# Two-layer vision transformer tower with mixture-of-experts and ternary feed-forward

A Trainium2 kernel in raw Bass, and a series of changes to it. Each change is traced through the code, then its result is given.

The kernel takes 32 images in eleven groups of three (111 tokens a group) through patch embedding, an attention layer with eight experts, and an attention layer with a ternary-weight feed-forward. Each engine runs its own program: `stage_a(0)` prepares the weights and starts group 0, `both(a, b)` overlaps layer 0 of one group with layer 1 of the group before it, and `stage_b` finishes the last group. The eight PSUM banks form two rings, three for `A_SLOTS` and five for `B_SLOTS`; `claim` makes the tensor engine wait until the previous filling of a bank is drained. Counting semaphores (`full`, `drained`, `w_in`, `part_hi`, `part_lo`, `wround`, `wq_ready` and others) order producers and consumers across the queues. The raw weights are staged in shared buffers such as `space1` and `space2`, so some loads wait on `part_lo` before they start.

## The inputs

The reference program's inputs, by name, type and shape:

~~~text
x: float32 [32, 3, 96, 96]
L0_tok_W: float32 [256, 768]
L0_tok_b: float32 [256]
L0_tok_cls_token: float32 [1, 1, 256]
L0_tok_pos_embedding: float32 [1, 37, 256]
L0_attn_q_heads: float32 [256, 256]
L0_attn_k_heads: float32 [256, 256]
L0_attn_v_heads: float32 [256, 256]
L0_attn_output_proj: float32 [256, 256]
L0_ffn_Wr: float32 [8, 256]
L0_ffn_We: float32 [8, 256, 256]
L1_attn_w_q: float32 [16, 64, 256]
L1_attn_w_k: float32 [16, 64, 256]
L1_attn_w_v: float32 [16, 64, 256]
L1_attn_w_o: float32 [1024, 256]
L1_ffn_w_gate: float32 [1024, 256]
L1_ffn_w_up: float32 [1024, 256]
L1_ffn_w_down: float32 [256, 1024]
~~~

## The kernel

This version passes the check below. Parts that the changes do not touch are left out, as marked.

~~~python
from contextlib import ExitStack
import numpy as np
import concourse.bass as bass
from concourse import mybir
F32 = mybir.dt.float32
F32R = mybir.dt.float32r
BF16 = mybir.dt.bfloat16
U32 = mybir.dt.uint32
ALU = mybir.AluOpType
ACT = mybir.ActivationFunctionType
AX = mybir.AxisListType
B, SIDE, PATCH, CH = 32, 96, 16, 3
PER_SIDE = SIDE // PATCH
S = PER_SIDE * PER_SIDE + 1
D = 256
PD = CH * PATCH * PATCH
IMG = 3
GT = IMG * S
NG = -(-B // IMG)
KP = PD // 128
KD = D // 128
H = 16
QUADS = 4
D0 = D // H
D1 = 64
W1 = H * D1
KO = W1 // 128
E = 8
CAP = int(S * 2 / E * 1.5) + 1
FF = 1024
KF = FF // 128
EPS = 1e-5
MASKED = -1e30
ROUND = 1.5 * 2.0 ** 23
def fillings(kind, numbers, ahead=0):
    return [(kind, u, ahead) for u in numbers]
A_SLOTS = (fillings("s0", (2, 3)) + fillings("p0", range(QUADS)) + fillings("o0", (0,)) + fillings("t0", (0,))
           + fillings("y0", (0,)) + fillings("h1t", (0,)) + fillings("tok", (0,), 1) + fillings("logit", (0,))
           + fillings("moe", (0,)) + fillings("place", (0,)) + fillings("moe", (1, 2, 3)) + fillings("qk0", (0,), 1)
           + fillings("v0", (0,), 1) + fillings("s0", (0, 1), 1))
B_SLOTS = (fillings("qk1", (3,)) + fillings("v1", (0,)) + fillings("s1", range(QUADS)) + fillings("v1", (1,))
           + fillings("p1", range(QUADS)) + fillings("o1", (0, 1)) + fillings("t1", (0,))
           + fillings("o1", (2, 3)) + fillings("y1", (0,)) + fillings("t1", (1,)) + fillings("xqt", (0,)) + fillings("gu", range(4)) + fillings("h2t", (0,), 1)
           + fillings("qk1", (0, 1), 1) + fillings("hqt", range(2)) + fillings("qk1", (2,), 1) + fillings("down", (0,)))
A_BANKS, B_BANKS = 3, 5
assert len(A_SLOTS) % A_BANKS == 0 and len(B_SLOTS) % B_BANKS == 0
KINDS = list(dict.fromkeys(k for k, _, _ in A_SLOTS + B_SLOTS))
FILLS = {k: [x for x, _, _ in A_SLOTS + B_SLOTS].count(k) for k in KINDS}
def vit_tower(nc, xp, consts, pos, cls, tokb, tokw, qk0w, v0w, o0w, wr, we, qk1w, v1w, o1w, wg, wu, wd, out):
    ctx = ExitStack()
    with ctx:
        def sb(name, shape, dt=F32):
            return ctx.enter_context(nc.sbuf_tensor(name, shape, dt))
        def sem(name):
            return ctx.enter_context(nc.semaphore(name))
# ... lines 56 to 141 left out
        up_raw = space1[:, 0:2048]
        down_raw = space1[:, 2048:4096]
        nmax1 = sb("nmax1", [GT, H])
        rsum1 = sb("rsum1", [GT, H])
# ... lines 146 to 153 left out
        xstep = sb("xstep", [GT, 1])
        xstep2 = sb("xstep2", [GT, 1])
        hstep = sb("hstep", [GT, 1])
        space2 = sb("space2", [128, 4096])
        relu = space2[0:GT, 0:1024].rearrange("p (u n) -> p u n", u=2)
        hid = space2[0:GT, 1024:2048].rearrange("p (u n) -> p u n", u=2)
        hidr = space2[0:GT, 2048:3072]
        hq = space2[0:GT, 3072:3584].bitcast(BF16)
        xr = space2[0:GT, 3584:3840]
        z2 = space2[0:GT, 3840:4096]
        o1w_raw = space2[:, 0:2048]
        gate_raw = space2[:, 2048:4096]
        ff_raw = (gate_raw, up_raw, down_raw)
        xq = sb("xq", [GT, D], BF16)
        xqt = sb("xqt", [128, KD, GT], BF16)
        hmax = sb("hmax", [GT, 2])
        hmax0 = sb("hmax0", [GT, 1])
        hsize = sb("hsize", [GT, 1])
        hscale = sb("hscale", [GT, 1])
        ystep = sb("ystep", [GT, 1])
        hqt = sb("hqt", [128, KF, GT], BF16)
        res = sb("res", [GT, D])
        stats = sb("stats", [GT, 4, 6])
        mv = sb("mv", [GT, 4, 2])
        lnv = sb("lnv", [GT, 4])
        rstd = sb("rstd", [GT, 4])
        banks = [ctx.enter_context(nc.psum_tensor(f"bank{i}", [128, 512], F32)) for i in range(8)]
        full = {k: sem("full_" + k) for k in KINDS}
        drained = {k: sem("drained_" + k) for k in KINDS if k not in ("s0", "s1", "y0", "gu")}
        w_in = {k: sem("in_" + k) for k in
                ["const", "tok", "l0", "wr", "we", "qk1", "v1", "o1", "gate", "up", "down"]}
        part_hi, part_lo = sem("part_hi"), sem("part_lo")
        h1t_parts, h2t_parts, t1_hi = sem("h1t_parts"), sem("h2t_parts"), sem("t1_hi")
        x_ready = sem("x_ready")
        out_done = sem("out_done")
        posb_sum = sem("posb_sum")
        tables_ready = sem("tables_ready")
        wabs_ready, wmean_ready = sem("wabs_ready"), sem("wmean_ready")
        winv_ready, gu_sq_ready, gu_size_ready = sem("winv_ready"), sem("gu_sq_ready"), sem("gu_size_ready")
        wclip, wround, wq_ready = sem("wclip"), sem("wround"), sem("wq_ready")
        wsum_full = sem("wsum_full")
        nmax_ready = [sem("nmax0_ready"), sem("nmax1_ready")]
        shifted = [sem("shifted0"), sem("shifted1")]
        probs = [sem("probs0"), sem("probs1")]
        rsum_ready = [sem("rsum0_ready"), sem("rsum1_ready")]
        ln_stats = [sem(f"ln_stats{i}") for i in range(4)]
        ln_var = [sem(f"ln_var{i}") for i in range(4)]
        ln_log = [sem(f"ln_log{i}") for i in range(4)]
        ln_rstd = [sem(f"ln_rstd{i}") for i in range(4)]
# ... lines 203 to 216 left out
        def bank_of(stage, kind, u=0):
            slots, n, base = (A_SLOTS, A_BANKS, 0) if stage == "A" else (B_SLOTS, B_BANKS, A_BANKS)
            return banks[base + [x[:2] for x in slots].index((kind, u)) % n]
        def drained_when(kind, u, g):
# ... lines 221 to 229 left out
        def claim(pe, stage, kind, u, g):
            slots, n = (A_SLOTS, A_BANKS) if stage == "A" else (B_SLOTS, B_BANKS)
            at = [x[:2] for x in slots].index((kind, u))
            turn = g - slots[at][2]
            while True:
                at -= n
                if at < 0:
                    at, turn = at + len(slots), turn - 1
                k, v, ahead = slots[at]
                if not isinstance(g, int):
                    pe.wait_ge(*drained_when(k, v, turn + ahead))
                elif turn + ahead >= NG:
                    continue
                elif turn + ahead >= 0:
                    pe.wait_ge(*drained_when(k, v, turn + ahead))
                return bank_of(stage, kind, u)
# ... lines 246 to 249 left out
        def _(sp):
            sp.dma_start(cst[:, :], consts).then_inc(w_in["const"], 16)
            sp.dma_start(pos_t[:, :, :], pos).then_inc(w_in["const"], 16)
            sp.dma_start(cls_t[:, :], cls).then_inc(w_in["const"], 16)
            sp.dma_start(tokb_t[:, :], tokb).then_inc(w_in["const"], 16)
            sp.dma_start(tokw_t[:, :, :], tokw).then_inc(w_in["tok"], 16)
            sp.dma_start(x_in[:, :, :], xp[0]).then_inc(x_ready, 16)
            sp.dma_start(qk0w_t[:, :, :], qk0w).then_inc(w_in["l0"], 16)
            sp.dma_start(v0w_t[:, :, :], v0w).then_inc(w_in["l0"], 16)
            sp.dma_start(o0w_t[:, :, :], o0w).then_inc(w_in["l0"], 16)
            sp.dma_start(wr_t[:, :, :], wr).then_inc(w_in["wr"], 16)
            sp.dma_start(we_raw, we).then_inc(w_in["we"], 16)
            sp.wait_ge(full["tok"], 1)
            sp.dma_start(x_in[:, :, :], xp[1]).then_inc(x_ready, 16)
            sp.dma_start(gate_raw, wg).then_inc(w_in["gate"], 16)
            sp.dma_start(v1w_raw, v1w).then_inc(w_in["v1"], 16)
            sp.dma_start(o1w_raw, o1w).then_inc(w_in["o1"], 16)
            sp.dma_start(qk1w_t[:, :, :], qk1w).then_inc(w_in["qk1"], 16)
            sp.wait_ge(part_lo, 2)
            sp.dma_start(up_raw, wu).then_inc(w_in["up"], 16)
            sp.wait_ge(part_lo, 4)
            sp.dma_start(down_raw, wd).then_inc(w_in["down"], 16)
            def store(g):
                sp.wait_ge(out_ready, g + 1)
                sp.dma_start(out[g], res[:, :]).then_inc(out_done, 16)
            with sp.Fori(1, NG - 1) as g:
                sp.wait_ge(full["tok"], g + 1)
                sp.dma_start(x_in[:, :, :], xp[g + 1]).then_inc(x_ready, 16)
                store(g - 1)
            store(NG - 2)
            store(NG - 1)
            sp.wait_ge(out_done, 16 * NG)
        @block.tensor
        def _(pe):
            def mm(o, l, r, first=True, last=True):
                return nc.tensor.matmul(o, l, r, start=first, stop=last)
            def mm_parts(o, l_hi, l_lo, r_hi, r_lo, first, last):
                mm(o, l_hi, r_hi, first, False)
                mm(o, l_hi, r_lo, False, False)
                return mm(o, l_lo, r_hi, False, last)
            def embed(g, halves=(0, 1)):
                if halves[0] == 0:
                    claim(pe, "A", "tok", 0, g)
                    pe.wait_ge(x_ready, 16 * g + 16)
                ps = bank_of("A", "tok")
                for m in halves:
                    for k in range(KP):
                        last = mm(ps[:, m * GT:(m + 1) * GT], tokw_t[:, k, m * 128:(m + 1) * 128], x_in[:, k, :],
                                  k == 0, k == KP - 1)
                if halves[-1] == KD - 1:
                    last.then_inc(full["tok"], 1)
            def project0(g, blocks=range(4)):
                if blocks[0] == 0:
                    claim(pe, "A", "qk0", 0, g)
                    pe.wait_ge(drained["tok"], g + 1)
                ps = bank_of("A", "qk0")
                for m in blocks:
                    for k in range(KD):
                        last = mm(ps[:, m * GT:(m + 1) * GT], qk0w_t[:, k, m * 128:(m + 1) * 128], h0t[:, k, :],
                                  k == 0, k == KD - 1)
                if blocks[-1] == 3:
                    last.then_inc(full["qk0"], 1)
            def values0(g):
                ps = claim(pe, "A", "v0", 0, g)
                for k in range(KD):
                    last = mm(ps[0:GT, 0:D], h0t[:, k, :], v0w_t[:, k, :], k == 0, k == KD - 1)
                last.then_inc(full["v0"], 1)
            def mask(ps):
                mm(ps[0:GT, 0:4 * GT], ident_b[0:GT, 0:GT], mask_b[:, :, :], True, False)
            def scores0(g, j):
                ps = claim(pe, "A", "s0", j, g)
                if j == 0:
                    pe.wait_ge(drained["qk0"], g + 1)
                mask(ps)
                for i in range(4):
                    r = slice(32 * j, 32 * j + 32)
                    last = mm(ps[0:GT, i * GT:(i + 1) * GT], q0[r, i % 2, i // 2, :], k0[r, i // 2, :], False, i == 3)
                last.then_inc(full["s0"], 1)
            def flip_probs(g, layer, j):
                ps = claim(pe, "AB"[layer], f"p{layer}", j, g)
                pe.wait_ge(probs[layer], QUADS * g + j + 1)
                src = (p0, p1)[layer]
                for i in range(4):
                    last = nc.tensor.transpose(ps[0:GT, i * GT:(i + 1) * GT], src[:, 4 * j + i, :], ident[0:GT, 0:GT])
                last.then_inc(full[f"p{layer}"], 1)
            def mix0(g, j):
                if j == 0:
                    claim(pe, "A", "o0", 0, g)
                    pe.wait_ge(drained["v0"], g + 1)
                ps = bank_of("A", "o0")
                pe.wait_ge(drained["p0"], QUADS * g + j + 1)
                for h in range(4 * j, 4 * j + 4):
                    last = mm(ps[0:GT, h * (D0 + 1):(h + 1) * (D0 + 1)], p0t[:, h, :], v0[:, h, :])
                if j == QUADS - 1:
                    last.then_inc(full["o0"], 1)
            def out0_flip(g):
                ps = claim(pe, "A", "t0", 0, g)
                pe.wait_ge(drained["o0"], g + 1)
                for k in range(KD):
                    last = nc.tensor.transpose(ps[:, k * GT:(k + 1) * GT], o0[:, k * 128:(k + 1) * 128], ident[0:GT, 0:GT])
                last.then_inc(full["t0"], 1)
            def out0(g):
                ps = claim(pe, "A", "y0", 0, g)
                pe.wait_ge(drained["t0"], g + 1)
                for k in range(KD):
                    mm(ps[0:GT, 0:D], o0t[:, k, :], o0w_t[:, k, :], k == 0, False)
                for k in range(KD):
                    last = mm(ps[0:GT, k * 128:(k + 1) * 128], h0t[:, k, :], ident, False, k == KD - 1)
                last.then_inc(full["y0"], 1)
            def h1_flip(g):
                ps = claim(pe, "A", "h1t", 0, g)
                pe.wait_ge(h1_ready, g + 1)
                for k in range(KD):
                    last = nc.tensor.transpose(ps[:, k * GT:(k + 1) * GT], h1[:, k * 128:(k + 1) * 128], ident[0:GT, 0:GT])
                last.then_inc(full["h1t"], 1)
            def route(g):
                ps = claim(pe, "A", "logit", 0, g)
                pe.wait_ge(drained["h1t"], g + 1)
                for k in range(KD):
                    last = mm(ps[0:GT, 0:E], h1t[:, k, :], wr_t[:, k, :], k == 0, k == KD - 1)
                last.then_inc(full["logit"], 1)
            def experts(g, u):
# ... lines 372 to 375 left out
                for k in range(KD):
                    last = mm_parts(ps[0:GT, :], h1t_hi[:, k, :], h1t_lo[:, k, :], we_hi[:, k, c], we_lo[:, k, c],
                                    k == 0, k == KD - 1)
                last.then_inc(full["moe"], 1)
            def places(g):
                ps = claim(pe, "A", "place", 0, g)
                pe.wait_ge(chosen_ready, g + 1)
                mm(ps[0:GT, 0:E], before_b[:, :], chosen[:, :]).then_inc(full["place"], 1)
            def h2_flip(g):
                ps = claim(pe, "B", "h2t", 0, g)
                pe.wait_ge(h2_ready, g + 1)
                for k in range(KD):
                    last = nc.tensor.transpose(ps[:, k * GT:(k + 1) * GT], h2[:, k * 128:(k + 1) * 128], ident[0:GT, 0:GT])
                last.then_inc(full["h2t"], 1)
            def project1(g, u):
                ps = claim(pe, "B", "qk1", u, g)
                if u == 0:
                    pe.wait_ge(drained["h2t"], g + 1)
                for m in range(4):
                    for k in range(KD):
                        c = (4 * u + m) * 128
                        last = mm(ps[:, m * GT:(m + 1) * GT], qk1w_t[:, k, c:c + 128], h2t[:, k, :], k == 0, k == KD - 1)
                last.then_inc(full["qk1"], 1)
            def values1(g, u):
                ps = claim(pe, "B", "v1", u, g)
# ... lines 401 to 403 left out
                for k in range(KD):
                    last = mm_parts(ps[0:GT, :], h2t_hi[:, k, :], h2t_lo[:, k, :], v1w_hi[:, k, c], v1w_lo[:, k, c],
                                    k == 0, k == KD - 1)
                last.then_inc(full["v1"], 1)
            def scores1(g, j):
                ps = claim(pe, "B", "s1", j, g)
                pe.wait_ge(drained["qk1"], 4 * g + 2 * (j // 2) + 2)
                mask(ps)
                r = slice(64 * (j % 2), 64 * (j % 2) + 64)
# ... lines 413 to 416 left out
            def mix1(g, j):
                ps = claim(pe, "B", "o1", j, g)
                if j == 0:
                    pe.wait_ge(drained["v1"], 2 * g + 2)
                pe.wait_ge(drained["p1"], QUADS * g + j + 1)
                for i in range(4):
# ... lines 423 to 425 left out
            def out1_flip(g, u):
                ps = claim(pe, "B", "t1", u, g)
                pe.wait_ge(drained["o1"], QUADS * g + 2 * u + 2)
                for i in range(4):
                    c = (4 * u + i) * 128
                    last = nc.tensor.transpose(ps[:, i * GT:(i + 1) * GT], o1[:, c:c + 128], ident[0:GT, 0:GT])
                last.then_inc(full["t1"], 1)
            def out1(g, half):
                ps = claim(pe, "B", "y1", 0, g) if half == 0 else bank_of("B", "y1")
                pe.wait_ge(drained["t1"], 2 * g + half + 1)
                for k in range(4 * half, 4 * half + 4):
                    last = mm_parts(ps[0:GT, 0:D], o1t_hi[:, k, :], o1t_lo[:, k, :], o1w_hi[:, k, :], o1w_lo[:, k, :],
                                    k == 0, k == KO - 1)
                if half:
                    last.then_inc(full["y1"], 1)
            def xq_flip(g):
                ps = claim(pe, "B", "xqt", 0, g)[:, :].bitcast(BF16)
                pe.wait_ge(xq_ready, g + 1)
                for k in range(KD):
                    last = nc.tensor.transpose(ps[:, k * 112:k * 112 + GT], xq[:, k * 128:(k + 1) * 128], ident_b[0:GT, 0:GT])
                last.then_inc(full["xqt"], 1)
            def gate_up(g, u):
                ps = claim(pe, "B", "gu", u, g)
                if u == 0:
                    pe.wait_ge(drained["xqt"], g + 1)
                    pe.wait_ge(wq_ready, 3)
                w = (gate_q, up_q)[u % 2]
                for k in range(KD):
                    last = mm(ps[0:GT, :], xqt[:, k, :], w[:, k, (u // 2) * 512:(u // 2) * 512 + 512], k == 0, k == KD - 1)
                last.then_inc(full["gu"], 1)
            def hq_flip(g, u):
                ps = claim(pe, "B", "hqt", u, g)[:, :].bitcast(BF16)
                pe.wait_ge(hq_ready, 2 * g + u + 1)
                for i in range(4):
                    c = (4 * u + i) * 128
                    last = nc.tensor.transpose(ps[:, i * 112:i * 112 + GT], hq[:, c:c + 128], ident_b[0:GT, 0:GT])
                last.then_inc(full["hqt"], 1)
            def down(g):
                ps = claim(pe, "B", "down", 0, g)
                pe.wait_ge(drained["hqt"], 2 * g + 2)
                for k in range(KF):
                    last = mm(ps[0:GT, 0:D], hqt[:, k, :], down_q[:, k, :], k == 0, k == KF - 1)
                last.then_inc(full["down"], 1)
            def sum_sizes():
                pe.wait_ge(wabs_ready, 3)
                mm(bank_of("B", "s1")[:, 0:3], ones[:, :], wabs[:, :]).then_inc(wsum_full, 1)
            def stage_a(g):
                embed(g)
                pe.wait_ge(w_in["l0"], 48)
                project0(g)
                values0(g)
                pe.wait_ge(tables_ready, 6)
                for j in range(QUADS):
                    scores0(g, j)
                for j in range(QUADS):
                    flip_probs(g, 0, j)
                for j in range(QUADS):
                    mix0(g, j)
                out0_flip(g)
                out0(g)
                sum_sizes()
                h1_flip(g)
                embed(g + 1)
                pe.wait_ge(w_in["wr"], 16)
                route(g)
                pe.wait_ge(part_lo, 4)
                experts(g, 0)
                places(g)
                experts(g, 1)
                experts(g, 2)
                experts(g, 3)
                project0(g + 1)
                values0(g + 1)
                scores0(g + 1, 0)
                scores0(g + 1, 1)
                h2_flip(g)
                pe.wait_ge(w_in["qk1"], 16)
                for u in range(3):
                    project1(g, u)
            def stage_b(g):
# ... lines 506 to 508 left out
                    scores1(g, j)
                values1(g, 1)
                for j in range(QUADS):
                    flip_probs(g, 1, j)
                mix1(g, 0)
                mix1(g, 1)
                out1_flip(g, 0)
                mix1(g, 2)
                mix1(g, 3)
                out1(g, 0)
                out1_flip(g, 1)
                out1(g, 1)
                xq_flip(g)
                for u in range(4):
                    gate_up(g, u)
                for u in range(2):
                    hq_flip(g, u)
                down(g)
            def both(a, b, more=True):
                scores0(a, 2)
                scores0(a, 3)
                project1(b, 3)
                flip_probs(a, 0, 0)
                values1(b, 0)
                flip_probs(a, 0, 1)
                for j in range(QUADS):
                    scores1(b, j)
                    if j < 2:
                        flip_probs(a, 0, 2 + j)
                    if j == 3:
                        values1(b, 1)
                    mix0(a, j)
                for j in range(QUADS):
                    flip_probs(b, 1, j)
                out0_flip(a)
                mix1(b, 0)
                mix1(b, 1)
                out0(a)
                out1_flip(b, 0)
                mix1(b, 2)
                mix1(b, 3)
                out1(b, 0)
                out1_flip(b, 1)
                h1_flip(a)
                if more:
                    embed(a + 1, (0,))
                route(a)
                if more:
                    embed(a + 1, (1,))
                experts(a, 0)
                places(a)
                out1(b, 1)
                experts(a, 1)
                experts(a, 2)
                experts(a, 3)
                if more:
                    project0(a + 1, (0, 1))
                xq_flip(b)
                if more:
                    project0(a + 1, (2, 3))
                for u in range(4):
                    gate_up(b, u)
                if more:
                    values0(a + 1)
                    scores0(a + 1, 0)
                h2_flip(a)
                if more:
                    scores0(a + 1, 1)
                project1(a, 0)
                project1(a, 1)
                hq_flip(b, 0)
                hq_flip(b, 1)
                project1(a, 2)
                down(b)
            pe.wait_ge(w_in["const"], 64)
            pe.wait_ge(w_in["tok"], 16)
            stage_a(0)
            pe.wait_ge(part_lo, 6)
            pe.wait_ge(wmean_ready, 1)
            both(1, 0)
            with pe.Fori(2, NG - 1) as g:
                both(g, g - 1)
            both(NG - 1, NG - 2, more=False)
            stage_b(NG - 1)
        @block.scalar
        def _(act):
            def copy(o, i, scale=1.0):
# ... lines 596 to 604 left out
            def keep_v0(g):
                act.wait_ge(full["v0"], g + 1)
                ps = bank_of("A", "v0")
                copy(v0[:, :, 0:D0], ps[0:GT, 0:D].rearrange("p (h d) -> p h d", h=H)).then_inc(drained["v0"], 1)
            def exponentials(g, layer, j):
                act.wait_ge(shifted[layer], QUADS * g + j + 1)
                p = (p0, p1)[layer][:, 4 * j:4 * j + 4, :]
                nc.scalar.activation(p, p, ACT.Exp).then_inc(probs[layer], 1)
            def keep_flipped(g, layer, j):
                act.wait_ge(full[f"p{layer}"], QUADS * g + j + 1)
                ps = bank_of("AB"[layer], f"p{layer}", j)
                copy((p0t, p1t)[layer][:, 4 * j:4 * j + 4, :], rows(ps, 4)[0:GT]).then_inc(drained[f"p{layer}"], 1)
            def keep_o0t(g):
                act.wait_ge(full["t0"], g + 1)
                copy(o0t[:, :, :], rows(bank_of("A", "t0"), KD)).then_inc(drained["t0"], 1)
            def keep_qk1(g, u):
                act.wait_ge(full["qk1"], 4 * g + u + 1)
                ps = rows(bank_of("B", "qk1", u), 4)
                dst = (q1, k1)[u % 2][:, 4 * (u // 2):4 * (u // 2) + 4, :]
                copy(dst, ps, D1 ** -0.5 if u % 2 == 0 else 1.0).then_inc(drained["qk1"], 1)
            def keep_v1(g, u):
                act.wait_ge(full["v1"], 2 * g + u + 1)
                ps = bank_of("B", "v1", u)
                copy(v1[:, 8 * u:8 * u + 8, 0:D1], ps[0:GT, :].rearrange("p (h d) -> p h d", h=8)).then_inc(drained["v1"], 1)
            def keep_flipped_rows(g, stage, kind, dst, hi):
                act.wait_ge(full[kind], g + 1)
                ps = rows(bank_of(stage, kind), KD)
                copy(dst, ps)
                copy(hi, ps).then_inc(drained[kind], 1)
# ... lines 634 to 636 left out
            def weight_hi(w_hi, raw, c):
                copy(w_hi[:, c], raw[:, c]).then_inc(part_hi, 1)
            def gap_exp(g):
                act.wait_ge(gap_ready, g + 1)
                nc.scalar.activation(egap[:, :], gap[:, :], ACT.Exp).then_inc(egap_ready, 1)
# ... lines 642 to 659 left out
            def keep_hqt(g, u):
                act.wait_ge(full["hqt"], 2 * g + u + 1)
                ps = bank_of("B", "hqt", u)[:, :].bitcast(BF16)[:, 0:4 * 112].rearrange("p (k t) -> p k t", k=4)
                copy(hqt[:, 4 * u:4 * u + 4, :], ps[:, :, 0:GT]).then_inc(drained["hqt"], 1)
            def ternary_round(i):
                act.wait_ge(winv_ready, 1)
                nc.scalar.activation(ff_raw[i], ff_raw[i], ACT.Identity, scale=winv[:, i:i + 1], bias=magic_t[:, :]).then_inc(wround, 1)
            def stage_a(g):
                keep_qk0(g)
                keep_v0(g)
                act.wait_ge(w_in["we"], 16)
                for j in range(QUADS):
                    weight_hi(we_part[0], we_raw, slice(1024 * j, 1024 * j + 1024))
                    exponentials(g, 0, j)
                for j in range(QUADS):
                    keep_flipped(g, 0, j)
                act.wait_ge(w_in["v1"], 16)
                weight_hi(v1w_part[0], v1w_raw, slice(0, 2048))
                act.wait_ge(w_in["o1"], 16)
                weight_hi(o1w_part[0], o1w_raw, slice(0, 2048))
                keep_o0t(g)
                ternary_round(0)
                keep_flipped_rows(g, "A", "h1t", h1t[:, :, :], h1t_hi[:, :, :])
                ternary_round(1)
                gap_exp(g)
                ternary_round(2)
                keep_qk0(g + 1)
                keep_v0(g + 1)
                keep_flipped_rows(g, "B", "h2t", h2t[:, :, :], h2t_hi[:, :, :])
                act.wait_ge(part_lo, 5)
                for u in range(3):
                    keep_qk1(g, u)
                exponentials(g + 1, 0, 0)
                exponentials(g + 1, 0, 1)
            def stage_b(g):
                keep_qk1(g, 3)
                keep_v1(g, 0)
                for j in range(QUADS):
                    exponentials(g, 1, j)
                keep_v1(g, 1)
                for j in range(QUADS):
# ... lines 701 to 710 left out
            def both(a, b, more=True):
                exponentials(a, 0, 2)
                keep_qk1(b, 3)
                keep_flipped(a, 0, 0)
# ... lines 715 to 744 left out
                if more:
                    exponentials(a + 1, 0, 0)
                    exponentials(a + 1, 0, 1)
            act.wait_ge(w_in["const"], 64)
            act.wait_ge(tables_ready, 6)
            stage_a(0)
# ... lines 751 to 756 left out
        def _(dve):
            def keep_h0t(g):
                dve.wait_ge(full["tok"], g + 1)
                ps = bank_of("A", "tok")[:, 0:KD * GT].rearrange("p (k i s) -> p k i s", k=KD, i=IMG)
                for k in range(KD):
                    last = nc.vector.tensor_tensor(h0t[:, k, :].rearrange("p (i s) -> p i s", i=IMG), ps[:, k],
                                                   pos_t[:, k:k + 1, :].to_broadcast([128, IMG, S]), ALU.add)
                last.then_inc(drained["tok"], 1)
            def shift(g, layer, j):
                dve.wait_ge(full[f"s{layer}"], QUADS * g + j + 1)
# ... lines 767 to 773 left out
                dve.wait_ge(shifted[layer], QUADS * g + j + 1)
            def normalise(g, layer, j, heads, width, dst):
                kind = f"o{layer}"
                per = FILLS[kind]
                dve.wait_ge(full[kind], per * g + j + 1)
                ps = bank_of("AB"[layer], kind, j)[0:GT, 0:heads * (width + 1)].rearrange("p (h d) -> p h d", h=heads)
                rs = (rsum0, rsum1)[layer][:, heads * j:heads * (j + 1)]
                nc.vector.reciprocal(rs, ps[:, :, width]).then_inc(rsum_ready[layer], 1)
                dve.wait_ge(rsum_ready[layer], per * g + j + 1)
                nc.vector.tensor_tensor(dst.rearrange("p (h d) -> p h d", h=heads), ps[:, :, 0:width],
                                        rs.unsqueeze(2).to_broadcast([GT, heads, width]), ALU.mult).then_inc(drained[kind], 1)
# ... lines 785 to 798 left out
            def weight_lo(number, parts, raw, c):
                dve.wait_ge(part_hi, number)
                nc.vector.tensor_tensor(parts[1][:, c], raw[:, c], parts[0][:, c].bitcast(F32), ALU.subtract).then_inc(part_lo, 1)
            def norm0_front(g):
                dve.wait_ge(full["y0"], g + 1)
                variance(g, 0, bank_of("A", "y0")[0:GT, 0:D])
            def norm0_back(g):
                standardise(g, 0, h1[:, :], bank_of("A", "y0")[0:GT, 0:D]).then_inc(h1_ready, 1)
            def choose(g):
                dve.wait_ge(full["logit"], g + 1)
                dve.nop(nofuse=True)
                lg = bank_of("A", "logit")[0:GT, 0:E]
                nc.vector.max(top[:, :], lg).then_inc(top_ready, 1)
                dve.wait_ge(top_ready, g + 1)
                dve.nop(nofuse=True)
                nc.vector.max_index(top_at[:, :], top[:, :], lg).then_inc(drained["logit"], 1)
                nc.vector.tensor_tensor(gap[:, :], top[:, 1:2], top[:, 0:1], ALU.subtract).then_inc(gap_ready, 1)
                dve.wait_ge(drained["logit"], g + 1)
                nc.vector.tensor_copy(top_atf[:, :], top_at[:, 0:2]).then_inc(atf_ready, 1)
                dve.wait_ge(atf_ready, g + 1)
                nc.vector.tensor_scalar(first[:, :], iota, top_atf[:, 0:1], None, ALU.is_equal).then_inc(onehot_ready, 1)
                nc.vector.tensor_scalar(second[:, :], iota, top_atf[:, 1:2], None, ALU.is_equal).then_inc(onehot_ready, 1)
                dve.wait_ge(onehot_ready, 2 * g + 2)
                nc.vector.tensor_tensor(chosen[:, :], first[:, :], second[:, :], ALU.add).then_inc(chosen_ready, 1)
            def gate_sum(g):
                dve.wait_ge(egap_ready, g + 1)
                nc.vector.tensor_scalar(esum[:, :], egap[:, :], 1.0, None, ALU.add).then_inc(esum_ready, 1)
                nc.vector.scalar_tensor_tensor(gate1[:, :], second[:, :], egap[:, :], first[:, :], ALU.mult, ALU.add).then_inc(gate1_ready, 1)
# ... lines 827 to 838 left out
            def add_experts(g, u):
                dve.wait_ge(full["moe"], 4 * g + u + 1)
                if u == 0:
                    dve.wait_ge(drained["place"], g + 1)
                ps = bank_of("A", "moe", u)
                for i in range(2):
                    e = 2 * u + i
                    if e > 0:
                        dve.wait_ge(drained["moe"], E * g + e)
                    nc.vector.scalar_tensor_tensor(acc[:, :], ps[0:GT, i * D:(i + 1) * D], gates[:, e:e + 1],
                                                   (h1 if e == 0 else acc)[:, :], ALU.mult, ALU.add).then_inc(drained["moe"], 1)
            def norm1_front(g):
                dve.wait_ge(drained["moe"], E * g + E)
                variance(g, 1, acc[:, :])
            def norm1_back(g):
# ... lines 854 to 912 left out
                dve.wait_ge(drained["down"], g + 1)
                variance(g, 3, z2[:, :])
                if later(g):
                    dve.wait_ge(out_done, 16 * g)
                standardise(g, 3, res[:, :], z2[:, :]).then_inc(out_ready, 1)
            def stage_a(g):
                keep_h0t(g)
                for j in range(QUADS):
                    shift(g, 0, j)
                    weight_lo(j + 1, we_part, we_raw, slice(1024 * j, 1024 * j + 1024))
                ternary_sum(0, "gate")
                ternary_sum(1, "up")
                ternary_sum(2, "down")
                normalise(g, 0, 0, H, D0, o0[:, :])
                weight_lo(5, v1w_part, v1w_raw, slice(0, 2048))
                norm0_front(g)
                ternary_sizes()
                norm0_back(g)
                weight_lo(6, o1w_part, o1w_raw, slice(0, 2048))
                ternary_keep(0)
                choose(g)
                gate_sum(g)
                gate_share(g)
                gate_softmax(g)
                keep_h0t(g + 1)
                gate_keep(g)
                for u in range(4):
                    add_experts(g, u)
                norm1_front(g)
                norm1_back(g)
                ternary_keep(1)
                shift(g + 1, 0, 0)
                shift(g + 1, 0, 1)
                ternary_keep(2)
            def stage_b(g):
                for j in range(QUADS):
                    shift(g, 1, j)
                for j in range(2):
                    normalise(g, 1, j, 4, D1, o1[:, 256 * j:256 * j + 256])
                o1t_low(g, 0)
                for j in range(2, QUADS):
                    normalise(g, 1, j, 4, D1, o1[:, 256 * j:256 * j + 256])
                o1t_low(g, 1)
                norm2_front(g)
# ... lines 957 to 1019 left out
            def ternary_sum(i, name):
                dve.wait_ge(w_in[name], 16)
                nc.vector.tensor_reduce(wabs[:, i:i + 1], ff_raw[i], AX.X, ALU.add, apply_absolute_value=True).then_inc(wabs_ready, 1)
            def ternary_sizes():
                dve.wait_ge(wsum_full, 1)
                nc.vector.tensor_scalar(wmean[:, :], bank_of("B", "s1")[:, 0:3], 1.0 / (D * FF), EPS, ALU.mult, ALU.max).then_inc(wmean_ready, 1)
                dve.wait_ge(wmean_ready, 1)
                nc.vector.reciprocal(winv[:, :], wmean[:, :]).then_inc(winv_ready, 1)
                nc.vector.tensor_tensor(gu_sq[:, :], wmean[:, 0:1], wmean[:, 0:1], ALU.mult).then_inc(gu_sq_ready, 1)
                dve.wait_ge(gu_sq_ready, 1)
                nc.vector.tensor_tensor(gu_size[:, :], gu_sq[:, :], wmean[:, 1:2], ALU.mult).then_inc(gu_size_ready, 1)
            def ternary_keep(i):
                dve.wait_ge(wround, i + 1)
                nc.vector.tensor_scalar(ff_raw[i], ff_raw[i], ROUND + 1.0, ROUND - 1.0, ALU.min, ALU.max).then_inc(wclip, 1)
                dve.wait_ge(wclip, i + 1)
                nc.vector.tensor_scalar(wq[:, i, :], ff_raw[i], ROUND, None, ALU.subtract).then_inc(wq_ready, 1)
            dve.wait_ge(w_in["const"], 64)
            for k in range(KD):
                nc.vector.tensor_scalar(pos_t[:, k, 1:S], pos_t[:, k, 1:S], tokb_t[:, k:k + 1], None, ALU.add).then_inc(posb_sum, 1)
                nc.vector.tensor_scalar(pos_t[:, k, 0:1], pos_t[:, k, 0:1], cls_t[:, k:k + 1], None, ALU.add).then_inc(posb_sum, 1)
            nc.vector.tensor_copy(ident_b[:, :], ident).then_inc(tables_ready, 1)
            nc.vector.tensor_copy(mask_b[:, :, :], mask_f.unsqueeze(1).to_broadcast([GT, 4, GT])).then_inc(tables_ready, 1)
            nc.vector.tensor_copy(before_b[:, :], before_f).then_inc(tables_ready, 1)
            nc.vector.memset(eps_t[:, :], EPS).then_inc(tables_ready, 1)
            nc.vector.memset(magic_t[:, :], ROUND).then_inc(tables_ready, 1)
            nc.vector.memset(mhalf[:, :], -0.5).then_inc(tables_ready, 1)
            nc.vector.memset(v0[:, :, D0:D0 + 1], 1.0)
            nc.vector.memset(ones[:, :], 1.0)
            dve.wait_ge(posb_sum, 2 * KD)
            stage_a(0)
            dve.wait_ge(gu_size_ready, 1)
            dve.wait_ge(wq_ready, 3)
            nc.vector.memset(v1[:, :, D1:D1 + 1], 1.0)
            both(1, 0)
            with dve.Fori(2, NG - 1) as g:
                both(g, g - 1)
            both(NG - 1, NG - 2, more=False)
            stage_b(NG - 1)
        @block.gpsimd
        def _(pool):
            def deviation(g, i):
                pool.wait_ge(ln_var[i], g + 1)
                pool.nop(nofuse=True)
                nc.gpsimd.tensor_scalar(lnv[:, i:i + 1], mv[:, i, 1:2], EPS, None, ALU.add).then_inc(ln_log[i], 1)
                pool.wait_ge(ln_log[i], g + 1)
                nc.gpsimd.tensor_tensor(rstd[:, i:i + 1], lnv[:, i:i + 1], mhalf[0:GT, :], ALU.pow).then_inc(ln_rstd[i], 1)
            def low_part(g, kind, lo, hi, whole, ready):
                pool.wait_ge(drained[kind], g + 1)
                nc.gpsimd.tensor_tensor(lo[:, :, :], whole[:, :, :], hi[:, :, :].bitcast(F32), ALU.subtract).then_inc(ready, 1)
            def turn(a, b):
                deviation(a, 0)
                low_part(a, "h1t", h1t_lo, h1t_hi, h1t, h1t_parts)
                if b is not None:
                    deviation(b, 2)
                deviation(a, 1)
                low_part(a, "h2t", h2t_lo, h2t_hi, h2t, h2t_parts)
                if b is not None:
                    deviation(b, 3)
            pool.wait_ge(tables_ready, 6)
            turn(0, None)
            with pool.Fori(1, NG) as g:
                turn(g, g - 1)
            deviation(NG - 1, 2)
            deviation(NG - 1, 3)
_ORDER = ["xp", "consts", "pos", "cls", "tokb", "tokw", "qk0w", "v0w", "o0w", "wr", "we", "qk1w", "v1w", "o1w", "wg", "wu", "wd"]
def kernel(**inputs):
    import concourse.bacc as _bacc
    from concourse.bass_utils import run_bass_kernel_spmd as _run
    a = {k: np.asarray(v) for k, v in inputs.items()}
    def rows(w, k):
        return np.ascontiguousarray(w.reshape(k, 128, -1).transpose(1, 0, 2))
    patches = a["x"].reshape(B, CH, PER_SIDE, PATCH, PER_SIDE, PATCH).transpose(0, 2, 4, 1, 3, 5).reshape(B, S - 1, PD)
    xs = np.zeros((NG * IMG, S, PD), patches.dtype)
    xs[:B, 1:] = patches
    xp = xs.reshape(NG, GT, KP, 128).transpose(0, 3, 2, 1)
    t = np.arange(GT)
    same = t[:, None] // S == t[None, :] // S
# ... lines 1097 to 1101 left out
    for par in range(2):
        consts[:, 128 + 2 * GT + par] = np.where(p // D0 % 2 == par, D0 ** -0.5, 0.0)
    consts[:, 130 + 2 * GT:] = np.arange(E)
    heads0 = [4 * j + 2 * t_ + par for t_ in range(2) for j in range(4) for par in range(2)]
    cols0 = np.concatenate([np.arange(h * D0, (h + 1) * D0) for h in heads0])
    qk0 = np.concatenate([a["L0_attn_q_heads"].T[:, cols0], a["L0_attn_k_heads"].T[:, cols0]], 1)
    def pair(w, half):
# ... lines 1109 to 1133 left out
    for name in _ORDER:
        v = np.ascontiguousarray(data[name])
        arrays[f"in_{name}"] = v
        args.append(nc.dram_tensor(f"in_{name}", v.shape, mybir.dt.from_np(v.dtype), kind="ExternalInput").ap())
    out = nc.dram_tensor("tokens_out", (NG, GT, D), F32, kind="ExternalOutput").ap()
# ... lines 1139 to 1142 left out
~~~

## The check

Each version is built for the chip and then run in the instruction-level simulator with its race detector on. The run must end, and the outputs must be finite and agree with the reference within bounds. A version can fail by a data race (a PSUM bank conflict among them), a semaphore race, a deadlock, NaN or inf, wrong values, a read of memory that it has not written, or a refusal by the build. The simulator fills memory that was never written with NaN and refuses most reads of bytes that still belong to an earlier tile.

## Change 1, to the kernel above

~~~diff
--- before.py
+++ after.py
@@ -31,6 +31,7 @@
 KF = FF // 128
 EPS = 1e-5
 MASKED = -1e30
+WARM_UP = 20
 ROUND = 1.5 * 2.0 ** 23
 def fillings(kind, numbers, ahead=0):
     return [(kind, u, ahead) for u in numbers]
@@ -187,6 +188,7 @@
         x_ready = sem("x_ready")
         out_done = sem("out_done")
         posb_sum = sem("posb_sum")
+        ones_ready = sem("ones_ready")
         tables_ready = sem("tables_ready")
         wabs_ready, wmean_ready = sem("wabs_ready"), sem("wmean_ready")
         winv_ready, gu_sq_ready, gu_size_ready = sem("winv_ready"), sem("gu_sq_ready"), sem("gu_size_ready")
@@ -264,11 +266,11 @@
             sp.dma_start(gate_raw, wg).then_inc(w_in["gate"], 16)
             sp.dma_start(v1w_raw, v1w).then_inc(w_in["v1"], 16)
             sp.dma_start(o1w_raw, o1w).then_inc(w_in["o1"], 16)
-            sp.dma_start(qk1w_t[:, :, :], qk1w).then_inc(w_in["qk1"], 16)
             sp.wait_ge(part_lo, 2)
             sp.dma_start(up_raw, wu).then_inc(w_in["up"], 16)
             sp.wait_ge(part_lo, 4)
             sp.dma_start(down_raw, wd).then_inc(w_in["down"], 16)
+            sp.dma_start(qk1w_t[:, :, :], qk1w).then_inc(w_in["qk1"], 16)
             def store(g):
                 sp.wait_ge(out_ready, g + 1)
                 sp.dma_start(out[g], res[:, :]).then_inc(out_done, 16)
@@ -287,6 +289,9 @@
                 mm(o, l_hi, r_hi, first, False)
                 mm(o, l_hi, r_lo, False, False)
                 return mm(o, l_lo, r_hi, False, last)
+            def keep_warm(n, bank):
+                for _ in range(n):
+                    mm(bank[:, 0:128], ones[:, :], ones[:, :])
             def embed(g, halves=(0, 1)):
                 if halves[0] == 0:
                     claim(pe, "A", "tok", 0, g)
@@ -481,9 +486,11 @@
                     flip_probs(g, 0, j)
                 for j in range(QUADS):
                     mix0(g, j)
+                keep_warm(0, bank_of("B", "v1"))
                 out0_flip(g)
                 out0(g)
                 sum_sizes()
+                keep_warm(0, bank_of("B", "v1"))
                 h1_flip(g)
                 embed(g + 1)
                 pe.wait_ge(w_in["wr"], 16)
@@ -518,9 +525,11 @@
                 out1(g, 0)
                 out1_flip(g, 1)
                 out1(g, 1)
+                keep_warm(0, bank_of("A", "tok"))
                 xq_flip(g)
                 for u in range(4):
                     gate_up(g, u)
+                keep_warm(0, bank_of("A", "tok"))
                 for u in range(2):
                     hq_flip(g, u)
                 down(g)
@@ -571,6 +580,9 @@
                 if more:
                     values0(a + 1)
                     scores0(a + 1, 0)
+                else:
+                    pe.wait_ge(drained["moe"], E * NG)
+                    keep_warm(0, bank_of("A", "tok"))
                 h2_flip(a)
                 if more:
                     scores0(a + 1, 1)
@@ -580,6 +592,8 @@
                 hq_flip(b, 1)
                 project1(a, 2)
                 down(b)
+            pe.wait_ge(ones_ready, 1)
+            keep_warm(WARM_UP, bank_of("B", "v1"))
             pe.wait_ge(w_in["const"], 64)
             pe.wait_ge(w_in["tok"], 16)
             stage_a(0)
@@ -922,8 +936,8 @@
                     weight_lo(j + 1, we_part, we_raw, slice(1024 * j, 1024 * j + 1024))
                 ternary_sum(0, "gate")
                 ternary_sum(1, "up")
+                normalise(g, 0, 0, H, D0, o0[:, :])
                 ternary_sum(2, "down")
-                normalise(g, 0, 0, H, D0, o0[:, :])
                 weight_lo(5, v1w_part, v1w_raw, slice(0, 2048))
                 norm0_front(g)
                 ternary_sizes()
@@ -1044,7 +1058,6 @@
             nc.vector.memset(magic_t[:, :], ROUND).then_inc(tables_ready, 1)
             nc.vector.memset(mhalf[:, :], -0.5).then_inc(tables_ready, 1)
             nc.vector.memset(v0[:, :, D0:D0 + 1], 1.0)
-            nc.vector.memset(ones[:, :], 1.0)
             dve.wait_ge(posb_sum, 2 * KD)
             stage_a(0)
             dve.wait_ge(gu_size_ready, 1)
@@ -1075,6 +1088,7 @@
                 low_part(a, "h2t", h2t_lo, h2t_hi, h2t, h2t_parts)
                 if b is not None:
                     deviation(b, 3)
+            nc.gpsimd.memset(ones[:, :], 1.0).then_inc(ones_ready, 1)
             pool.wait_ge(tables_ready, 6)
             turn(0, None)
             with pool.Fori(1, NG) as g:
~~~

The change moves the `ones` memset to gpsimd behind `ones_ready`, adds `keep_warm` calls (twenty warm-up matmuls, the rest zero-count), loads `qk1w_t` last, and runs `normalise` before `ternary_sum(2, "down")`. Two things are to be checked: whether every PE read of `ones` follows its memset, and whether the new order on the sync and vector queues leaves no cycle of waits through `part_lo`, `wabs_ready` and `drained["o0"]`.

`nc.gpsimd.memset(ones[:, :], 1.0).then_inc(ones_ready, 1)` is the first instruction on the gpsimd queue. The tensor queue opens with `pe.wait_ge(ones_ready, 1)`, and both printed readers, the twenty warm-up matmuls and `sum_sizes`, stand behind it, so the reads follow the memset. The warm-up writes `banks[4]` (slot 1 of `B_SLOTS`). The B fillings in `stage_a` use banks 3, 5, 6 and 7, and `values1(0, 0)` starts bank 4 afresh at `k == 0`.

`part_lo` reaches 4 through `shift`, `weight_hi` and `weight_lo`, none of which needs `w_in["qk1"]`; PE asks for that only after `h2_flip(0)`. `normalise` waits for `full["o0"]`, posted by `mix0`, ahead of `sum_sizes` and its `pe.wait_ge(wabs_ready, 3)`. `ternary_sum(2, "down")` needs the load released at `part_lo` 4 and gives the third `wabs_ready` before `ternary_sizes` waits for `wsum_full`. None of these waits points back.

The added `pe.wait_ge(drained["moe"], E * NG)` asks for 88, which is 8 per group over 11 groups, and `norm1_front(10)` waits for the same count. The zero-count calls issue nothing.

Verdict: it passes the check.

Result: the version passed the check.

## Change 2, to the kernel above

~~~diff
--- before.py
+++ after.py
@@ -669,20 +669,19 @@
                 keep_v0(g)
                 act.wait_ge(w_in["we"], 16)
                 for j in range(QUADS):
+                    exponentials(g, 0, j)
                     weight_hi(we_part[0], we_raw, slice(1024 * j, 1024 * j + 1024))
-                    exponentials(g, 0, j)
                 for j in range(QUADS):
                     keep_flipped(g, 0, j)
                 act.wait_ge(w_in["v1"], 16)
                 weight_hi(v1w_part[0], v1w_raw, slice(0, 2048))
+                keep_o0t(g)
                 act.wait_ge(w_in["o1"], 16)
                 weight_hi(o1w_part[0], o1w_raw, slice(0, 2048))
-                keep_o0t(g)
+                keep_flipped_rows(g, "A", "h1t", h1t[:, :, :], h1t_hi[:, :, :])
                 ternary_round(0)
-                keep_flipped_rows(g, "A", "h1t", h1t[:, :, :], h1t_hi[:, :, :])
+                gap_exp(g)
                 ternary_round(1)
-                gap_exp(g)
-                ternary_round(2)
                 keep_qk0(g + 1)
                 keep_v0(g + 1)
                 keep_flipped_rows(g, "B", "h2t", h2t[:, :, :], h2t_hi[:, :, :])
~~~

The change reorders the scalar engine's `stage_a`, putting `exponentials`, `keep_o0t` and the `h1t` copies ahead of weight work, and rewrites its sequence of `ternary_round` calls. Two things are to be checked: whether `wround` reaches the count that each `ternary_keep` waits for, and whether the new order of `weight_hi`, `exponentials` and `keep_o0t` forms no cycle with the vector engine's waits on `part_hi`.

Each `ternary_round` call adds one to `wround`, and `ternary_keep(i)` waits for `i + 1`. The rewritten list calls `ternary_round(0)` and `ternary_round(1)` and has no `ternary_round(2)`, so `stage_a` brings `wround` to 2. On the vector queue `ternary_keep(0)` and `ternary_keep(1)` pass, two `shift(g + 1, ...)` calls follow, and `ternary_keep(2)`, the last call of `stage_a`, waits for 3.

The scalar engine finishes its own `stage_a` and comes to `both`, which opens with `exponentials(a, 0, 2)`. For `a` = 1 that waits for `shifted[0]` at 4 + 2 + 1 = 7. Four shifts of group 0 and two of group 1 make 6; the seventh is behind `ternary_keep(2)` on the vector queue. Vector waits for scalar and scalar for vector.

The other reordering is harmless. `exponentials(g, 0, j)` needs only `shift(g, 0, j)`, and `weight_lo(j + 1, ...)` then gets its `part_hi`. `keep_o0t` needs `normalise`, which stands before `weight_lo(5, ...)` and `weight_lo(6, ...)`. The deadlock comes from the missing third round.

Verdict: it deadlocks.

Result: the version deadlocked.

~~~text
DeadlockException: Deadlock detected!
simulate(): machine quiescent with 19 timeline(s) still parked — deadlock:
  core 0 I-1672: parked on SemWait { wait: SyncWait { sync_type: semaphore, id: 175, ant_name: Some("shifted0"), wait_mode: sem_ge_imm, wait_value: Some(7), wait_reg: None }, receive_overhead_ns: 8 }
  core 0 I-1674: parked on DeviceAcquire { device: Engine { engine: Activation, component: WAIT_STAGE }, role: OTHER, parts: DeviceParts { mask: 65535, mode: 0 } }
  core 0 I-1676: parked on DeviceAcquire { device: Engine { engine: Activation, component: WAIT_STAGE }, role: OTHER, parts: DeviceParts { mask: 65535, mode: 0 } }
  core 0 I-1678: parked on DeviceAcquire { device: Engine { engine: Activation, component: WAIT_STAGE }, role: OTHER, parts: DeviceParts { mask: 65535, mode: 0 } }
[cut]
~~~

## Change 3, to the kernel above

~~~diff
--- before.py
+++ after.py
@@ -31,6 +31,7 @@
 KF = FF // 128
 EPS = 1e-5
 MASKED = -1e30
+WARM_UP = 20
 ROUND = 1.5 * 2.0 ** 23
 def fillings(kind, numbers, ahead=0):
     return [(kind, u, ahead) for u in numbers]
@@ -187,6 +188,7 @@
         x_ready = sem("x_ready")
         out_done = sem("out_done")
         posb_sum = sem("posb_sum")
+        ones_ready = sem("ones_ready")
         tables_ready = sem("tables_ready")
         wabs_ready, wmean_ready = sem("wabs_ready"), sem("wmean_ready")
         winv_ready, gu_sq_ready, gu_size_ready = sem("winv_ready"), sem("gu_sq_ready"), sem("gu_size_ready")
@@ -264,11 +266,11 @@
             sp.dma_start(gate_raw, wg).then_inc(w_in["gate"], 16)
             sp.dma_start(v1w_raw, v1w).then_inc(w_in["v1"], 16)
             sp.dma_start(o1w_raw, o1w).then_inc(w_in["o1"], 16)
-            sp.dma_start(qk1w_t[:, :, :], qk1w).then_inc(w_in["qk1"], 16)
             sp.wait_ge(part_lo, 2)
             sp.dma_start(up_raw, wu).then_inc(w_in["up"], 16)
             sp.wait_ge(part_lo, 4)
             sp.dma_start(down_raw, wd).then_inc(w_in["down"], 16)
+            sp.dma_start(qk1w_t[:, :, :], qk1w).then_inc(w_in["qk1"], 16)
             def store(g):
                 sp.wait_ge(out_ready, g + 1)
                 sp.dma_start(out[g], res[:, :]).then_inc(out_done, 16)
@@ -287,6 +289,9 @@
                 mm(o, l_hi, r_hi, first, False)
                 mm(o, l_hi, r_lo, False, False)
                 return mm(o, l_lo, r_hi, False, last)
+            def keep_warm(n):
+                for _ in range(n):
+                    mm(bank_of("A", "tok")[:, 0:128], ones[:, :], ones[:, :])
             def embed(g, halves=(0, 1)):
                 if halves[0] == 0:
                     claim(pe, "A", "tok", 0, g)
@@ -518,9 +523,11 @@
                 out1(g, 0)
                 out1_flip(g, 1)
                 out1(g, 1)
+                keep_warm(0)
                 xq_flip(g)
                 for u in range(4):
                     gate_up(g, u)
+                keep_warm(0)
                 for u in range(2):
                     hq_flip(g, u)
                 down(g)
@@ -571,6 +578,8 @@
                 if more:
                     values0(a + 1)
                     scores0(a + 1, 0)
+                else:
+                    keep_warm(0)
                 h2_flip(a)
                 if more:
                     scores0(a + 1, 1)
@@ -580,6 +589,8 @@
                 hq_flip(b, 1)
                 project1(a, 2)
                 down(b)
+            pe.wait_ge(ones_ready, 1)
+            keep_warm(WARM_UP)
             pe.wait_ge(w_in["const"], 64)
             pe.wait_ge(w_in["tok"], 16)
             stage_a(0)
@@ -922,8 +933,8 @@
                     weight_lo(j + 1, we_part, we_raw, slice(1024 * j, 1024 * j + 1024))
                 ternary_sum(0, "gate")
                 ternary_sum(1, "up")
+                normalise(g, 0, 0, H, D0, o0[:, :])
                 ternary_sum(2, "down")
-                normalise(g, 0, 0, H, D0, o0[:, :])
                 weight_lo(5, v1w_part, v1w_raw, slice(0, 2048))
                 norm0_front(g)
                 ternary_sizes()
@@ -1044,7 +1055,6 @@
             nc.vector.memset(magic_t[:, :], ROUND).then_inc(tables_ready, 1)
             nc.vector.memset(mhalf[:, :], -0.5).then_inc(tables_ready, 1)
             nc.vector.memset(v0[:, :, D0:D0 + 1], 1.0)
-            nc.vector.memset(ones[:, :], 1.0)
             dve.wait_ge(posb_sum, 2 * KD)
             stage_a(0)
             dve.wait_ge(gu_size_ready, 1)
@@ -1075,6 +1085,7 @@
                 low_part(a, "h2t", h2t_lo, h2t_hi, h2t, h2t_parts)
                 if b is not None:
                     deviation(b, 3)
+            nc.gpsimd.memset(ones[:, :], 1.0).then_inc(ones_ready, 1)
             pool.wait_ge(tables_ready, 6)
             turn(0, None)
             with pool.Fori(1, NG) as g:
~~~

The change moves the `ones` memset to gpsimd behind `ones_ready`, adds twenty warm-up matmuls into the `tok` bank plus zero-count `keep_warm` calls, loads `qk1w_t` last, and runs `normalise` before `ternary_sum(2, "down")`. Two things are to be checked: whether `embed(0)` overwrites everything the warm-up leaves where `keep_h0t` reads, and whether the reordered loads and vector work leave no cycle of waits through `part_lo` and `wabs_ready`.

The `tok` slot is number 10 of `A_SLOTS`, so the warm-up writes `banks[1]`, columns 0 to 127, on all 128 partitions, with no `then_inc`; `full["tok"]` stays 0 and `keep_h0t` does not start. `embed(0)` follows on the same queue. It writes columns 0 to 110 and 111 to 221 of the same 128 partitions, each half opening with `k == 0` as its start flag. The Trainium skill's page "PSUM — Partial Sum Buffer" states that such a matmul overwrites its output. `keep_h0t` reads `0:KD * GT`, columns 0 to 221, so everything it reads is new. `ones` itself is covered by `pe.wait_ge(ones_ready, 1)` ahead of the warm-up.

`qk1w_t` now loads after `sp.wait_ge(part_lo, 4)`. Those four counts come from the first vector loop, which depends on `part_hi` and `full["s0"]`, while `w_in["qk1"]` is awaited only behind `h2_flip`. From other engines `normalise` needs `full["o0"]` alone, posted before PE reaches `sum_sizes`. `ternary_sum(2, "down")` then supplies the third `wabs_ready`, still ahead of `ternary_sizes`. Each of these waits has its increment on an earlier step, and `keep_warm(0)` issues nothing.

Verdict: it passes the check.

Result: the version passed the check.

## Change 4, to the kernel above

~~~diff
--- before.py
+++ after.py
@@ -163,6 +163,7 @@
         z2 = space2[0:GT, 3840:4096]
         o1w_raw = space2[:, 0:2048]
         gate_raw = space2[:, 2048:4096]
+        down_raw = space2[:, 0:2048]
         ff_raw = (gate_raw, up_raw, down_raw)
         xq = sb("xq", [GT, D], BF16)
         xqt = sb("xqt", [128, KD, GT], BF16)
@@ -267,7 +268,7 @@
             sp.dma_start(qk1w_t[:, :, :], qk1w).then_inc(w_in["qk1"], 16)
             sp.wait_ge(part_lo, 2)
             sp.dma_start(up_raw, wu).then_inc(w_in["up"], 16)
-            sp.wait_ge(part_lo, 4)
+            sp.wait_ge(part_lo, 6)
             sp.dma_start(down_raw, wd).then_inc(w_in["down"], 16)
             def store(g):
                 sp.wait_ge(out_ready, g + 1)
~~~

The change places `down_raw` in the first half of `space2`, the bytes of `o1w_raw`, and makes its load wait for `part_lo` to reach 6 instead of 4. Two things are to be checked: whether `part_lo` can reach 6 without the vector engine first needing `w_in["down"]`, and whether every reader of `o1w_raw` has finished when the load of `down_raw` starts.

`part_lo` is raised once by each `weight_lo` call on the vector queue. The loop in `stage_a` makes four calls, numbers 1 to 4. Then come `ternary_sum(0, "gate")`, `ternary_sum(1, "up")`, `ternary_sum(2, "down")`, `normalise`, and only after them `weight_lo(5, ...)` and `weight_lo(6, ...)`. The load of `up_raw` needs 2, so the first two sums pass.

`ternary_sum(2, "down")` opens with `dve.wait_ge(w_in[name], 16)`. Those 16 come only from `sp.dma_start(down_raw, wd)`, which now stands behind `sp.wait_ge(part_lo, 6)`. The count is 4; the fifth and sixth increments are behind the sum on the vector queue. Sync waits for vector and vector for sync. `normalise` is stuck there too, so `drained["o0"]` stays 0, `out0_flip` stops at its wait for it and `keep_o0t` waits for `full["t0"]`.

The readers of `o1w_raw` would be safe. `o1w_raw` is read by `weight_hi(o1w_part[0], ...)`, which gives `part_hi` 6, and by `weight_lo(6, ...)`, which waits for that 6 and gives `part_lo` 6. A load behind 6 follows both readers, but 6 is never reached and the kernel deadlocks.

Verdict: it deadlocks.

Result: the version deadlocked.

~~~text
DeadlockException: Deadlock detected!
simulate(): machine quiescent with 26 timeline(s) still parked — deadlock:
  core 0 I-1641: parked on SemWait { wait: SyncWait { sync_type: semaphore, id: 103, ant_name: Some("full_t0"), wait_mode: sem_ge_imm, wait_value: Some(1), wait_reg: None }, receive_overhead_ns: 8 }
  core 0 I-1643: parked on DeviceAcquire { device: Engine { engine: Activation, component: WAIT_STAGE }, role: OTHER, parts: DeviceParts { mask: 65535, mode: 0 } }
  core 0 I-1645: parked on DeviceAcquire { device: Engine { engine: Activation, component: WAIT_STAGE }, role: OTHER, parts: DeviceParts { mask: 65535, mode: 0 } }
  core 0 I-1646: parked on DeviceAcquire { device: Engine { engine: Activation, component: WAIT_STAGE }, role: OTHER, parts: DeviceParts { mask: 65535, mode: 0 } }
[cut]
~~~
